# A change to a kernel

A Trainium2 kernel in raw Bass. Each change is traced through the code before it is run; then its result is given, and at the end why.

## The inputs

From the reference program:

~~~python
kernel_name = 'mk_gps_d4_gnn_r16_1f8160'
~~~

The reference program's inputs, by name, type and shape:

~~~text
x: float32 [3125, 256]
src: int32 [50000]
dst: int32 [50000]
edge_weight: float32 [50000]
L0_gnn_W: float32 [256, 256]
L0_gnn_att_src: float32 [4, 64]
L0_gnn_att_dst: float32 [4, 64]
L0_gnn_bias: float32 [256]
L0_gnn_gamma: float32 [256]
L0_gnn_beta: float32 [256]
L0_mix_w_qkv: float32 [256, 768]
L0_mix_b_qkv: float32 [768]
L0_mix_kln_g: float32 [32]
L0_mix_kln_b: float32 [32]
L0_mix_vln_g: float32 [32]
L0_mix_vln_b: float32 [32]
L0_mix_w1: float32 [256, 256]
L0_mix_b1: float32 [256]
L0_mix_w2: float32 [256, 256]
L0_mix_b2: float32 [256]
L0_ffn_gate_w: float32 [256, 8]
L0_ffn_gate_b: float32 [8]
L0_ffn_W1: float32 [8, 256, 512]
L0_ffn_b1: float32 [8, 512]
L0_ffn_W2: float32 [8, 512, 256]
L0_ffn_b2: float32 [8, 256]
L1_gnn_c1_w1: float32 [256, 256]
L1_gnn_c1_b1: float32 [256]
L1_gnn_c1_w2: float32 [256, 256]
L1_gnn_c1_b2: float32 [256]
L1_gnn_c1_g: float32 [256]
L1_gnn_c1_b: float32 [256]
L1_gnn_bn1_g: float32 [256]
L1_gnn_bn1_b: float32 [256]
L1_gnn_c2_w1: float32 [256, 256]
L1_gnn_c2_b1: float32 [256]
L1_gnn_c2_w2: float32 [256, 256]
L1_gnn_c2_b2: float32 [256]
L1_gnn_c2_g: float32 [256]
L1_gnn_c2_b: float32 [256]
L1_gnn_bn2_g: float32 [256]
L1_gnn_bn2_b: float32 [256]
L1_mix_W_qkv: float32 [256, 384]
L1_mix_W_out: float32 [128, 256]
L1_mix_b_out: float32 [256]
L1_ffn_Wg: float32 [256, 8]
L1_ffn_bg: float32 [8]
L1_ffn_bias: float32 [8]
L1_ffn_W1: float32 [8, 256, 512]
L1_ffn_b1: float32 [8, 512]
L1_ffn_W2: float32 [8, 512, 256]
L1_ffn_b2: float32 [8, 256]
L2_gnn_W: float32 [256, 256]
L2_gnn_att_src: float32 [8, 32]
L2_gnn_att_dst: float32 [8, 32]
L2_gnn_bias: float32 [256]
L2_gnn_gamma: float32 [256]
L2_gnn_beta: float32 [256]
L2_mix_W_qkv: float32 [256, 768]
L2_mix_b_qkv: float32 [768]
L2_mix_W_out: float32 [256, 256]
L2_mix_b_out: float32 [256]
L2_ffn_attention_mask: float32 [8, 1, 1, 256]
L2_ffn_wr: float32 [256, 1]
L2_ffn_br: float32 [1]
L2_ffn_w1: float32 [256, 1024]
L2_ffn_b1: float32 [1024]
L2_ffn_w2: float32 [1024, 256]
L2_ffn_b2: float32 [256]
L3_gnn_W1: float32 [256, 512]
L3_gnn_b1: float32 [512]
L3_gnn_W2: float32 [512, 512]
L3_gnn_b2: float32 [512]
L3_gnn_W3: float32 [512, 256]
L3_gnn_b3: float32 [256]
L3_mix_wq: float32 [256, 256]
L3_mix_wk: float32 [256, 256]
L3_mix_wv: float32 [256, 256]
L3_mix_wo: float32 [256, 256]
L3_mix_bo: float32 [256]
L3_mix_ln_k_g: float32 [64]
L3_mix_ln_k_b: float32 [64]
L3_mix_ln_v_g: float32 [64]
L3_mix_ln_v_b: float32 [64]
L3_ffn_Wr: float32 [256, 8]
L3_ffn_br: float32 [8]
L3_ffn_ln_g: float32 [8, 256]
L3_ffn_ln_b: float32 [8, 256]
L3_ffn_W1: float32 [8, 256, 1024]
L3_ffn_b1: float32 [8, 1024]
L3_ffn_W2: float32 [8, 1024, 256]
L3_ffn_b2: float32 [8, 256]
~~~

## The kernel

This version passes the check below. Parts that the changes do not touch are left out, as marked.

~~~python
import numpy as np
import concourse.bass as bass
from concourse import mybir
from contextlib import ExitStack
F32 = mybir.dt.float32
BF16 = mybir.dt.bfloat16
U16 = mybir.dt.uint16
I32 = mybir.dt.int32
ALU = mybir.AluOpType
ACT = mybir.ActivationFunctionType
AX = mybir.AxisListType.X
N, D, E = 3125, 256, 50000
P, T = 125, 25
# ... lines 14 to 34 left out
    def of(self, *key):
        name, v = self.steps.get(key, ("none", 1))
        return self.sem(name), v
    def last(self, name):
        return self.sem(name), self.value[name]
class Banks:
# ... lines 41 to 43 left out
    def restart(self):
        self.n, self.held = 0, [None] * 8
    def clear(self):
        self.held = [None] * 8
    def take(self, *key, lo=0, hi=8):
        self.n += 1
        i = lo + self.n % (hi - lo)
        before, self.held[i], self.where[key] = self.held[i], key, i
        return self.aps[i], before
    def of(self, *key):
        return self.aps[self.where.get(key, 0)]
class Count:
    def __call__(self, *a, **k):
        return self
    matmul = transpose = activation = tensor_copy = tensor_tensor = tensor_scalar = tensor_reduce = __call__
    scalar_tensor_tensor = tensor_tensor_reduce = tensor_tensor_scan = reciprocal = bn_stats = bn_aggr = __call__
    memset = iota = affine_select = dma_start = indirect_dma_start = drain = wait_ge = then_inc = __call__
    def value_load(self, *a, **k):
        return 0
def bcast(v, n, k=1):
    s = list(v.shape)
    return v.unsqueeze(k).broadcast_to(s[:k] + [n] + s[k:])
def rows(v, n):
    return v.rearrange("(t p) f -> p t f", p=n)
def program(nc, inp, out):
    ctx = ExitStack()
    book = Book(lambda name: ctx.enter_context(nc.semaphore(name)))
    put, land, of, last = book.put, book.land, book.of, book.last
    arena = ctx.enter_context(nc.sbuf_tensor("arena", [128, WORDS], F32))
    banks = Banks([ctx.enter_context(nc.psum_tensor(f"bank{i}", [128, 512], F32)) for i in range(8)])
    def at(off, *dims, p=P, dt=F32):
        n = int(np.prod(dims))
        words = n if dt in (F32, I32) else (n + 1) // 2
        assert off + words <= WORDS, (off, words)
        v = arena[0:p, off:off + words]
        if dt != F32:
            v = v.bitcast(dt)
            v = v[:, 0:n]
        if len(dims) == 2:
            v = v.rearrange("p (a b) -> p a b", a=dims[0])
        elif len(dims) == 3:
            v = v.rearrange("p (a b c) -> p a b c", a=dims[0], b=dims[1])
        return v
    def dd(name, shape, dt=F32):
        return nc.dram_tensor(name, shape, dt, kind="Internal").ap()
    def vec_n(name):
        src = inp[name] if len(inp[name].shape) == 1 else inp[name].rearrange("a b -> (a b)")
        return src.partition_broadcast(P)
    def mat(src):
        return src.rearrange("(k p) f -> p k f", p=128)
    def vec_t(sp, dst, src):
        return sp.dma_start(dst, src.rearrange("(k p) -> p k", p=128), allow_slow_non_contiguous=True)
    def rest(e, k):
        e.drain().then_inc(book.sem("rest"), 1)
        e.wait_ge(book.sem("rest"), 5 * k)
        return k
    X0, XN0, S0 = 0, 6400, 12800
    K0 = 49700
    Q0 = K0 - 4500
    X = at(X0, T, D)
    XN = at(XN0, T, D)
    XT = at(S0, 2, N, p=128)
    ident = at(K0, 128, p=128)
    ones = at(K0 + 128, 128, p=128)
    iota8 = at(K0 + 256, 8)
    bmask32 = at(K0 + 264, 128, p=128)
    bmask64 = at(K0 + 392, 128, p=128)
    tri = at(K0 + 520, 125)
    SM = K0 + 645
    st6 = at(SM, T, 6)
    mv = at(SM + 150, T, 2)
    rs = at(SM + 200, T)
    rs2 = at(SM + 225, T)
    PV = SM + 250
    SLOTS, NT = 250, 32
    upper = at(PV, P)
    k250 = at(PV + 125, T)
    kj = at(PV + 150, NT)
    kti = at(PV + 182, NT, dt=I32)
    XS = dd("XS", [SLOTS * NT, D])
# ... lines 124 to 129 stand in the diff
        e.memset(ones, 1.0).then_inc(*put("const"))
        e.memset(upper, 1.0).then_inc(*put("const"))
        e.memset(bmask32, 1.0).then_inc(*put("const"))
        e.memset(bmask64, 1.0).then_inc(*put("const"))
        e.wait_ge(*last("const"))
        e.affine_select(out=ident, in_=ident, compare_op=ALU.not_equal, fill=1.0, base=0, pattern=[[-1, 128]],
                        channel_multiplier=1).then_inc(*put("const"))
        e.affine_select(out=tri, in_=ones[0:P, 0:P], compare_op=ALU.is_gt, fill=0.0, base=0, pattern=[[-1, P]],
                        channel_multiplier=1).then_inc(*put("const"))
        e.affine_select(out=upper, in_=upper, compare_op=ALU.is_gt, fill=0.0, base=0, pattern=[[1, P]],
                        channel_multiplier=-1).then_inc(*put("const"))
        for m, c in ((bmask32, 32), (bmask64, 64)):
            v = m.rearrange("p (b c) -> p b c", c=c)
            e.affine_select(out=v, in_=v, compare_op=ALU.is_ge, fill=0.0, base=0, pattern=[[-c, 128 // c], [0, c]],
                            channel_multiplier=1).then_inc(*put("const"))
            e.wait_ge(*last("const"))
            e.affine_select(out=v, in_=v, compare_op=ALU.is_ge, fill=0.0, base=c - 1,
                            pattern=[[c, 128 // c], [0, c]], channel_multiplier=-1).then_inc(*put("const"))
        for e8 in range(8):
            e.memset(iota8[:, e8:e8 + 1], float(8 - e8)).then_inc(*put("const"))
        e.iota(kti, pattern=[[1, NT]], base=0, channel_multiplier=0).then_inc(*put("const", "consts"))
    def consts_dve(e):
        e.wait_ge(*of("consts"))
        e.tensor_copy(kj, kti).then_inc(*put("const_v"))
        e.wait_ge(*last("const_v"))
        e.tensor_scalar(k250, kj[:, 0:T], 250.0, None, ALU.mult).then_inc(*put("const_v"))
    def consts_sp(e):
        e.dma_start(X, rows(inp["x"], P)).then_inc(*land("x", "x"))
        e.wait_ge(*of("x"))
    def clear_sp(e):
        e.dma_start(XS.rearrange("(a p) f -> p a f", p=P), bcast(zeros, 2 * NT)).then_inc(*land("clear", "clear"))
        e.wait_ge(*of("clear"))
    HALVES = ((0, 13), (13, 25))
    def norm_tiles_dve(e, g, src, dst, by=None):
        for i, (t0, t1) in enumerate(HALVES):
            for t in range(t0, t1):
                if by:
                    e.wait_ge(*of(*by(t)))
                ins = e.bn_stats(st6[:, t, :], src[:, t, :])
            ins.then_inc(*put("norm_v"))
            e.wait_ge(*last("norm_v"))
            for t in range(t0, t1):
                ins = e.bn_aggr(mv[:, t, :], st6[:, t, :])
            ins.then_inc(*put("norm_v"))
            e.wait_ge(*last("norm_v"))
            e.tensor_scalar(rs2[:, t0:t1], mv[:, t0:t1, 1], 1e-5, None, ALU.add).then_inc(*put("norm_v", g, "var", i))
            e.wait_ge(*of(g, "std", i))
            e.reciprocal(rs[:, t0:t1], rs[:, t0:t1]).then_inc(*put("norm_v"))
            e.wait_ge(*last("norm_v"))
            e.scalar_tensor_tensor(out=rs2[:, t0:t1], in0=mv[:, t0:t1, 0], scalar=-1.0, in1=rs[:, t0:t1],
                                   op0=ALU.mult, op1=ALU.mult).then_inc(*put("norm_v", g, "coef", i))
            for t in range(t0, t1):
                if t % 2 == 0:
                    e.tensor_scalar(dst[:, t, :], src[:, t, :], mv[:, t, 0:1], rs[:, t:t + 1], ALU.subtract,
                                    ALU.mult).then_inc(*put("norm_v", g, "tile", t))
    def norm_tiles_act(e, g, src, dst):
        for i, (t0, t1) in enumerate(HALVES):
            e.wait_ge(*of(g, "var", i))
            e.activation(rs[:, t0:t1], rs2[:, t0:t1], ACT.Sqrt).then_inc(*put("norm_s", g, "std", i))
            e.wait_ge(*of(g, "coef", i))
            for t in range(t0, t1):
                if t % 2:
                    e.activation(dst[:, t, :], src[:, t, :], ACT.Identity, bias=rs2[:, t:t + 1],
                                 scale=rs[:, t:t + 1]).then_inc(*put("norm_s", g, "tile", t))
    def turn_pe(e, g, src, ready):
        for c, (n0, w) in enumerate(CH):
            for kk in range(2):
                ps, before = banks.take(g, "turned", c, kk)
                if before:
                    e.wait_ge(*of(*before))
                for i in range(w // P):
                    t = n0 // P + i
                    if kk == 0:
                        e.wait_ge(*of(*ready(t)))
                    ins = e.transpose(ps[:, i * P:(i + 1) * P], src[:, t, kk * 128:(kk + 1) * 128], ident[0:P, 0:P])
                ins.then_inc(*put("turn_p", g, "turn", c, kk))
    def turn_dve(e, g, dst):
        for c, (n0, w) in enumerate(CH):
            e.wait_ge(*of(g, "turn", c, 0))
            e.tensor_copy(dst[:, 0, n0:n0 + w], banks.of(g, "turned", c, 0)[:, 0:w]).then_inc(
# ... lines 210 to 543 left out
        ps, before = banks.take(g, "ctx")
# ... lines 545 to 672 left out
        ps, before = banks.take(g, "norms")
# ... lines 674 to 707 left out
        def take(x, dst):
            for t in range(T):
                if t % 2:
                    e.wait_ge(*of(g + x, "mm", t))
                    if x == "v":
                        e.wait_ge(*of(g, "turn", len(CH) - 1, 1))
                    e.activation(dst[:, t, :], banks.of(g + x, "out", t)[0:P, 0:D], ACT.Copy).then_inc(
                        *put("mix_s", g + x, "out", t))
# ... lines 716 to 749 left out
        def take(x, dst, f):
            for t in range(T):
                if t % 2 == 0:
                    e.wait_ge(*of(g + x, "mm", t))
                    if x == "v" and t == 0:
                        e.wait_ge(*of(g, "turn", len(CH) - 1, 1))
                    e.tensor_tensor(dst[:, t, :], banks.of(g + x, "out", t)[0:P, 0:D], m2b[:, f:f + D],
                                    ALU.add).then_inc(*put("mix_v", g + x, "out", t))
# ... lines 758 to 893 left out
    def moe_pool(e, m):
# ... lines 895 to 909 left out
        for t in range(T):
            for i in range(2):
                if n > 7:
                    e.wait_ge(*of(g, "added", n - 8))
# ... lines 914 to 919 left out
        ps, before = banks.take(g, "logits")
# ... lines 921 to 1020 left out
    def moe_dve(e, m):
# ... lines 1022 to 1024 left out
        ps = banks.of(g, "logits")[0:P, 0:200].rearrange("p (t e) -> p t e", e=8)
# ... lines 1026 to 1104 left out
        for t in range(T):
            for i in range(2):
# ... lines 1107 to 1111 left out
                ins.then_inc(*put("moe_v", g, "added", n))
                if i:
                    book.steps[g, "x", "done", t] = book.steps[g, "added", n]
# ... lines 1115 to 1137 left out
        ps, before = banks.take(g, "w")
        if before:
            e.wait_ge(*of(*before))
        e.wait_ge(*of(g, "loads"))
        for t in range(T):
            for k in range(2):
                ins = e.matmul(ps[0:P, t:t + 1], XT[:, k, t * P:(t + 1) * P], f2wr[:, k:k + 1], start=(k == 0),
                               stop=(k == 1))
        ins.then_inc(*put("half_p", g, "wmm"))
        ps, before = banks.take(g, "wT")
        if before:
            e.wait_ge(*of(*before))
        e.wait_ge(*of(g, "w"))
        e.transpose(ps[0:T, 0:P], f2wN, ident[0:P, 0:P]).then_inc(*put("half_p", g, "wTmm"))
        for ci, (n0, w) in enumerate(CH):
            i = ci % 2
            for oo in range(8):
                ps, before = banks.take(g, "h", ci, oo)
                if before:
                    e.wait_ge(*of(*before))
                for kk in range(2):
                    ins = e.matmul(ps[:, 0:w], f2W1[:, kk, oo * 128:(oo + 1) * 128], XT[:, kk, n0:n0 + w],
                                   start=(kk == 0), stop=(kk == 1))
                ins.then_inc(*put("half_p", g, "hmm", ci, oo))
            for j in range(w // P):
                t = n0 // P + j
                ps, before = banks.take(g, "y", t)
                if before:
                    e.wait_ge(*of(*before))
                for kk in range(8):
                    if j == 0:
                        e.wait_ge(*of(g, "h", ci, kk))
                    ins = e.matmul(ps[0:P, 0:D], f2H[i][:, kk, j * P:(j + 1) * P], f2W2[:, kk, :], start=(kk == 0),
                                   stop=(kk == 7))
                ins.then_inc(*put("half_p", g, "ymm", t))
    def l2_ffn_act(e):
        g = "f2"
        for ci, (n0, w) in enumerate(CH):
            for oo in range(8):
                e.wait_ge(*of(g, "hmm", ci, oo))
                if ci > 1 and oo == 0:
                    e.wait_ge(*of(g, "ymm", sum(CH[ci - 2]) // P - 1))
                e.activation(f2H[ci % 2][:, oo, 0:w], banks.of(g, "h", ci, oo)[:, 0:w], ACT.Gelu_apprx_tanh,
                             bias=f2b1[:, oo:oo + 1]).then_inc(*put("half_s", g, "h", ci, oo))
    def l2_ffn_dve(e):
        g = "f2"
        e.wait_ge(*of(g, "wmm"))
        e.wait_ge(*of(g, "loads"))
        e.tensor_scalar(f2wN, banks.of(g, "w")[0:P, 0:T], f2br[:, 0:1], None, ALU.add).then_inc(*put("half_v", g, "w"))
        e.wait_ge(*of(g, "wTmm"))
        e.tensor_copy(f2tmp, banks.of(g, "wT")[0:T, 0:P]).then_inc(*put("half_v", g, "wT"))
        e.memset(f2r, 0.0).then_inc(*put("half_v"))
        e.tensor_tensor(X, X, XN, ALU.add).then_inc(*put("half_v"))
        e.wait_ge(*of(g, "row"))
        n = 0
        for ci, (n0, w) in enumerate(CH):
            t0, t1 = n0 // P, (n0 + w) // P
            for t in range(t0, t1):
                sc, lo, hi = f2wN[:, t:t + 1], t * P, (t + 1) * P
                e.wait_ge(*last("half_v"))
                if t:
                    e.tensor_scalar(f2jk[:, 0:lo], f2row[:, 0:lo], sc, None, ALU.is_ge, ALU.add,
                                    accum_out=f2r[:, 0, t:t + 1]).then_inc(*put("half_v"))
                e.wait_ge(*last("half_v"))
                e.tensor_scalar(f2jk[:, lo:N], f2row[:, lo:N], sc, None, ALU.is_gt, ALU.add,
                                accum_out=f2r[:, 1, t:t + 1]).then_inc(*put("half_v"))
                e.wait_ge(*last("half_v"))
                e.scalar_tensor_tensor(out=f2jk[:, lo:hi], in0=f2row[:, lo:hi], scalar=sc, in1=tri, op0=ALU.is_equal,
                                       op1=ALU.mult, accum_out=f2r[:, 2, t:t + 1]).then_inc(*put("half_v"))
            e.wait_ge(*last("half_v"))
            r0 = f2r[:, 0, t0:t1]
            settle(e, e.tensor_tensor(r0, r0, f2r[:, 1, t0:t1], ALU.add), "half_v")
            settle(e, e.tensor_tensor(r0, r0, f2r[:, 2, t0:t1], ALU.add), "half_v")
            settle(e, e.tensor_scalar(r0, r0, 1560.5, None, ALU.is_lt), "half_v")
            settle(e, e.tensor_tensor(f2cf[:, t0:t1], r0, f2wN[:, t0:t1], ALU.mult), "half_v")
            for t in range(t0, t1):
                y = f2Y[n % 2]
                n += 1
                e.wait_ge(*of(g, "ymm", t))
                settle(e, e.tensor_tensor(y, banks.of(g, "y", t)[0:P, 0:D], f2b2, ALU.add), "half_v", g, "y", t)
                e.scalar_tensor_tensor(out=X[:, t, :], in0=y, scalar=f2cf[:, t:t + 1], in1=X[:, t, :], op0=ALU.mult,
                                       op1=ALU.add).then_inc(*put("half_v", g, "x", "done", t))
# ... lines 1220 to 1226 stand in the diff
    efirst = at(Q0 + 2080, KC, p=128)
    sRf, sRb = at(Q0 + 2496, 512, p=ROWS), at(Q0 + 3008, 512, p=ROWS)
    sB = [at(Q0 + 3520 + ROWS * i, ROWS, p=8) for i in range(4)]
    ncnt, nempty, ndinv = at(Q0 + 3936, T), at(Q0 + 3961, T), at(Q0 + 3986, T)
    J128 = at(Q0 + 4011, 128, p=128)
    eTK = at(Q0 + 4139, KC, p=T, dt=BF16)
    iotaL, iotaP = at(Q0 + 4347, P, p=128), at(Q0 + 4472, 1, p=128)
    J104 = J128[0:ROWS, 128 - ROWS:128]
    VAL = at(42000, NB, 6)
    ADR = at(44400, NB, dt=I32)
    p0 = XN0
    pSI, pDI = at(p0, NB, dt=I32), at(p0 + 400, NB, dt=I32)
    pT, pL, pW = at(p0 + 800, NB), at(p0 + 1200, NB), at(p0 + 1600, NB)
    pONE = at(p0 + 2000, 1, dt=BF16)
    pSLOT, pC1, pC2 = (at(p0 + 2400 + 400 * i, NB) for i in range(3))
    pSLOT_K = at(p0 + 2800, KC, p=128)
    pCS, pNCH, pTOT, pUP, pBASE = (at(p0 + 3600 + 32 * i, T, p=128) for i in range(5))
    pJK = [at(41300 + 250 * i, 4, 125, dt=BF16) for i in range(2)]
    pNT, pIDB = at(p0 + 3928, 125, dt=BF16), at(p0 + 3992, 126, dt=BF16)
    pROW = [at(p0 + 4056 + 250 * i, 4, 125, p=100, dt=BF16) for i in range(2)]
    pTMP = at(p0 + 4600, 5, NB)
    pSEL = at(p0 + 4600, 20, T)
    pST = at(p0 + 6600, NB, T, dt=BF16)
    pHI, pLO = at(p0 + 11600, NB, T, dt=BF16), at(p0 + 16600, NB, T, dt=BF16)
    pHB = at(p0 + 21600, T, NB + 1)
    pSL = [at(p0 + 31640 + 1250 * i, 20, P, dt=BF16) for i in range(2)]
    pLR = [at(p0 + 21600 + 5000 * i, PB, P, dt=BF16) for i in range(2)]
    pTR = [at(p0 + 24100 + 5000 * i, PB, P, p=T, dt=BF16) for i in range(2)]
    pPAD = at(p0 + 31640, KC, 6, p=128)
    REC = dd("REC", [128 * KC, 6])
    LROW, TROW = dd("LROW", [NB, P], BF16), dd("TROW", [NB, P], BF16)
    SLR, STR, DLR = (dd(n, [ROWS, 512], BF16) for n in ("SLR", "STR", "DLR"))
    DSTR = dd("DSTR", [1, 512 * ROWS + 2])
    def prep_pool(e):
        e.iota(iotaL.bitcast(I32), pattern=[[1, P]], base=0, channel_multiplier=0).then_inc(*put("prep_g"))
        e.iota(iotaP.bitcast(I32), pattern=[[1, 1]], base=0, channel_multiplier=1).then_inc(*put("prep_g"))
        e.iota(etidi, pattern=[[1, KC]], base=0, channel_multiplier=0).then_inc(*put("prep_g", "p", "iotas"))
        e.memset(J128, 0.0).then_inc(*put("prep_g"))
        e.wait_ge(*last("prep_g"))
        e.affine_select(out=J128, in_=J128, compare_op=ALU.not_equal, fill=1.0, base=-127, pattern=[[1, 128]],
                        channel_multiplier=1).then_inc(*put("prep_g", "p", "J"))
        for b in range(NB):
            if b % PB == 0:
                e.wait_ge(*of("p", "address", b // PB))
                if b == 0:
                    e.wait_ge(*of("p", "padded"))
            if b > 7:
                e.wait_ge(*of("p", "moved", b - 8))
            e.indirect_dma_start(out=REC[:, :], out_offset=bass.IndirectOffsetOnAxis(ap=ADR[:, b:b + 1], axis=0),
                                 in_=VAL[:, b, :], in_offset=None).then_inc(*land("sort%d" % (b % 8), "p", "moved", b))
        for i in range(8):
            e.wait_ge(*of("p", "moved", NB - 1 - i))
    def prep_sp(e):
        e.dma_start(pDI, inp["dst"].rearrange("(p b) -> p b", b=NB)).then_inc(*land("edges"))
        e.dma_start(pSI, inp["src"].rearrange("(p b) -> p b", b=NB)).then_inc(*land("edges"))
        e.dma_start(pW, inp["edge_weight"].rearrange("(p b) -> p b", b=NB)).then_inc(
            *land("edges", "p", "edges"))
        e.wait_ge(*of("p", "pad"))
        e.dma_start(REC.rearrange("(p k) c -> p (k c)", p=128), pPAD.rearrange("p k c -> p (k c)")).then_inc(
            *land("prep_pad", "p", "padded"))
        for i, (dst, key) in enumerate(((LROW, "lrow"), (TROW, "trow"))):
            e.wait_ge(*of("p", key))
            e.dma_start(dst.rearrange("(q r) c -> r q c", r=100), pROW[i]).then_inc(*land("prep_rows", "p", "rows"))
        e.wait_ge(*of("p", "rows"))
        e.wait_ge(*of("p", "split"))
        for i in range(NB // PB):
            if i > 1:
                e.wait_ge(*of("p", "pairsmm", 10 * i - 11))
            e.dma_start(pLR[i % 2], LROW[i * PB:(i + 1) * PB, :].partition_broadcast(P)).then_inc(*land("prep_b%d" % (i % 2)))
            e.dma_start(pTR[i % 2], TROW[i * PB:(i + 1) * PB, :].partition_broadcast(T)).then_inc(
                *land("prep_b%d" % (i % 2), "p", "piece", i))
    def prep_pe(e):
        e.wait_ge(*of("p", "tl"))
        for i, src in enumerate((pL, pT)):
            ps, before = banks.take("p", ("lrow", "trow")[i])
            if before:
                e.wait_ge(*of(*before))
            for q in range(4):
                ins = e.transpose(ps[0:100, q * 125:(q + 1) * 125], src[:, q * 100:(q + 1) * 100], ident[0:P, 0:P])
            ins.then_inc(*put("prep_p", "p", "rowmm", i))
# ... lines 1307 to 1322 left out
        def ranks(n):
            i, r = n // 10, n % 10
            if r == 0:
                ps, before = banks.take("p", "rank", i, lo=6, hi=8)
# ... lines 1327 to 1333 left out
        for n in range(NB // 4):
# ... lines 1335 to 1337 left out
            if q == 0:
                ps, before = banks.take("p", "sel", 2 * i + c, hi=6)
# ... lines 1340 to 1347 left out
            ps, before = banks.take("p", "pairs", n, hi=6)
# ... lines 1349 to 1380 left out
    def prep_dve(e):
# ... lines 1382 to 1420 left out
        settle(e, e.tensor_scalar(pNCH, pNCH, MAGIC, None, ALU.add), "prep_v")
        settle(e, e.tensor_scalar(pNCH, pNCH, MAGIC, None, ALU.subtract), "prep_v")
# ... lines 1423 to 1432 left out
        for t0 in range(0, T, 5):
            q = pHB[:, t0:t0 + 5, 0:NB]
            hi, lo = (v[:, :, t0:t0 + 5].rearrange("p b t -> p t b") for v in (pHI, pLO))
            settle(e, e.tensor_scalar(pTMP, q, HUGE, None, ALU.add), "prep_v")
            settle(e, e.tensor_scalar(hi, pTMP, HUGE, None, ALU.subtract), "prep_v")
            settle(e, e.tensor_tensor(lo, q, hi, ALU.subtract), "prep_v", "p", "split")
# ... lines 1439 to 1446 left out
        for i in range(NB // PB):
# ... lines 1448 to 1459 left out
            settle(e, e.tensor_scalar(c1, c1, MAGIC, None, ALU.add), "prep_v")
            settle(e, e.tensor_scalar(c1, c1, MAGIC, None, ALU.subtract), "prep_v")
            settle(e, e.scalar_tensor_tensor(out=s, in0=c1, scalar=-128.0, in1=s, op0=ALU.mult, op1=ALU.add), "prep_v")
            settle(e, e.scalar_tensor_tensor(out=s, in0=s, scalar=float(KC), in1=c1, op0=ALU.mult, op1=ALU.add), "prep_v")
# ... lines 1464 to 1471 left out
        settle(e, e.tensor_scalar(eTK, etid[0:T, :], iotaP[0:T, :], None, ALU.is_equal), "prep_v", "p", "tiles")
    r0 = XN0
    rREC = at(r0, KC, 6, p=128)
    rDST, rPREV, rNEXT = (at(r0 + 2496 + 512 * i, 512, p=ROWS) for i in range(3))
    rROW = [at(r0 + 4032 + 256 * i, 512, p=ROWS, dt=BF16) for i in range(3)]
    rNEb = at(r0 + 4800, KC, p=128)
# ... lines 1478 to 1509 left out
            if before:
                e.wait_ge(*of(*before))
            e.wait_ge(*of("o", key + "row"))
            for g in range(4):
                ins = e.transpose(ps[:, g * ROWS:(g + 1) * ROWS], src[:, g * 128:(g + 1) * 128], ident[0:ROWS, 0:ROWS])
            ins.then_inc(*put("order_p", "o", key + "mm"))
        ps, before = banks.take("o", "rb")
        if before:
            e.wait_ge(*of(*before))
        e.wait_ge(*of("o", "neb"))
        for g in range(4):
            ins = e.matmul(ps[0:ROWS, (3 - g) * 128:(4 - g) * 128], rNEb.rearrange("p (r g) -> p g r", g=4)[:, g, :], J128,
                           start=True, stop=True)
        ins.then_inc(*put("order_p", "o", "rbmm"))
        e.wait_ge(*of("o", "ends"))
        ps, before = banks.take("o", "ends2")
        if before:
            e.wait_ge(*of(*before))
        for i in range(4):
            ins = e.matmul(ps[0:8, i * ROWS:(i + 1) * ROWS], rB[i], ident[0:ROWS, 0:ROWS] if i < 2 else J104, start=True,
                           stop=True)
        ins.then_inc(*put("order_p", "o", "endsmm"))
    def order_act(e):
        for i in range(3):
            e.wait_ge(*of("o", "rowmm", i))
            e.activation(rROW[i], banks.of("o", "row", i)[0:ROWS, :], ACT.Copy).then_inc(*put("order_s", "o", "row", i))
    def order_dve(e):
        e.memset(rEDGE[:, 0:1], -7.0).then_inc(*put("order_v"))
        e.memset(rEDGE[:, 1:2], -9.0).then_inc(*put("order_v", "o", "edge"))
        e.wait_ge(*of("o", "rec"))
        e.tensor_copy(eidx, rREC[:, :, 0]).then_inc(*put("order_v"))
        e.tensor_copy(edl, rREC[:, :, 1]).then_inc(*put("order_v"))
        e.tensor_copy(ew, rREC[:, :, 2]).then_inc(*put("order_v"))
        e.wait_ge(*of("o", "rowmm", 3))
        e.tensor_copy(rDST, banks.of("o", "row", 3)[0:ROWS, :]).then_inc(*put("order_v", "o", "row", 3))
        e.wait_ge(*of("o", "near"))
        e.wait_ge(*last("order_v"))
        e.tensor_tensor(rPREV, rDST, rPREV, ALU.not_equal).then_inc(*put("order_v", "o", "firstrow"))
        e.tensor_tensor(rNEXT, rDST, rNEXT, ALU.not_equal).then_inc(*put("order_v", "o", "nebrow"))
        e.wait_ge(*last("order_v"))
        e.tensor_scalar(sRf, rPREV, -BIG, None, ALU.mult).then_inc(*put("order_v"))
        for key, dst in (("first", efirst), ("neb", rNEb)):
            e.wait_ge(*of("o", key + "mm"))
            e.tensor_copy(dst.rearrange("p (r g) -> p g r", g=4), banks.of("o", key)[:, 0:KC].rearrange(
                "p (g r) -> p g r", g=4)).then_inc(*put("order_v", "o", key))
        e.wait_ge(*of("o", "rbmm"))
        settle(e, e.tensor_scalar(sRb, banks.of("o", "rb")[0:ROWS, :], -BIG, None, ALU.mult), "order_v", "o", "rb")
        for i, src in enumerate((sRf, sRb)):
            e.tensor_copy(rB[2 * i], src[:, 0:1].broadcast_to([ROWS, 8])).then_inc(*put("order_v"))
            settle(e, e.tensor_reduce(rB[2 * i + 1][:, 0:1], src, AX, ALU.min), "order_v")
            settle(e, e.tensor_copy(rB[2 * i + 1][:, 1:8], rB[2 * i + 1][:, 0:1].broadcast_to([ROWS, 7])), "order_v", "o",
                   "ends")
        e.memset(sRf[:, 0:1], -BIG).then_inc(*put("order_v"))
        e.memset(sRb[:, 0:1], -BIG).then_inc(*put("order_v"))
        e.wait_ge(*of("o", "endsmm"))
        for i in range(4):
            e.tensor_copy(sB[i], banks.of("o", "ends2")[0:8, i * ROWS:(i + 1) * ROWS]).then_inc(
                *put("order_v", "o", "ends2"))
    RING, SRING = 6, 4
    PASSES = []
    class Pass:
        def __init__(self, g, table, width, acc, ring, weight=None, factor=None, extra=None):
            self.g, self.table, self.width, self.acc0 = g, table, width, acc
            self.weight, self.factor, self.extra = weight, factor, extra
            self.heads = 0 if factor is None else factor.shape[2]
            self.full = width + self.heads
            self.G = [at(ring + i * self.full, self.full, p=128) for i in range(RING)]
            self.S = [at(ring + RING * self.full + i * P, P, p=128) for i in range(SRING)]
            self.acc = at(acc, T, self.full)
            self.end = ring + RING * self.full + SRING * P
    def pass_begin_dve(e, m):
        e.memset(m.acc, 0.0).then_inc(*put("pass_v"))
        e.tensor_scalar(etidi, etid, float(m.full), None, ALU.mult).then_inc(*put("pass_v"))
    def pass_pool(e, m, ready=None):
        if ready:
            e.wait_ge(*of(*ready))
        for k in range(KC):
            if k >= RING:
                e.wait_ge(*of(m.g, "summed", k - RING))
            e.indirect_dma_start(out=m.G[k % RING][:, 0:m.width], out_offset=None, in_=m.table[:, :],
# ... lines 1590 to 1597 stand in the diff
            if m.heads:
                e.wait_ge(*of(m.g, "extra", k))
                e.wait_ge(*of(m.g, "weighed", k))
            else:
                e.wait_ge(*of(m.g, "rows", k))
            e.matmul(ps[0:P, 0:m.full], m.S[k % SRING], m.G[k % RING], start=True, stop=True).then_inc(
                *put("pass_p", m.g, "summed", k))
    def pass_act(e, m):
        for k in range(KC):
            if k >= RING:
                e.wait_ge(*of(m.g, "summed", k - RING))
            e.activation(m.G[k % RING][:, m.width:m.full], m.extra[:, k, :], ACT.Copy).then_inc(
                *put("pass_s", m.g, "extra", k))
    def pass_dve(e, m):
        offs = []
        def onehot(k):
            if k < KC:
                if k >= SRING:
                    e.wait_ge(*of(m.g, "summed", k - SRING))
                if m.weight is None:
                    ins = e.tensor_scalar(m.S[k % SRING], iotaL, edl[:, k:k + 1], None, ALU.is_equal)
                else:
                    ins = e.tensor_scalar(m.S[k % SRING], iotaL, edl[:, k:k + 1], m.weight[:, k:k + 1], ALU.is_equal,
                                          ALU.mult)
                ins.then_inc(*put("pass_v", m.g, "onehot", k))
        def weigh(k):
            c = m.width // m.heads
            v = m.G[k % RING][:, 0:m.width].rearrange("p (h c) -> p h c", c=c)
            e.wait_ge(*of(m.g, "rows", k))
            e.tensor_tensor(v, v, bcast(m.factor[:, k, :], c, 2), ALU.mult).then_inc(*put("pass_v", m.g, "weighed", k))
        def add(k):
            if k % 16 == 0:
                offs[:] = [0] * 16 if e is count else nc.values_load_multi_w_load_instructions(
                    etidi[0:1, k:k + 16], engines=(mybir.EngineType.DVE,), min_val=0, max_val=(T - 1) * m.full,
                    skip_runtime_bounds_check_because="a tile's number, 0 to 24, times the width of a tile")[1]
            o = arena[0:P, bass.ds(offs[k % 16] + m.acc0, m.full)]
            e.wait_ge(*of(m.g, "summed", k))
            e.wait_ge(*last("pass_v"))
            e.tensor_tensor(o, banks.of(m.g, "added", k)[0:P, 0:m.full], o, ALU.add).then_inc(*put("pass_v", m.g, "added", k))
        e.wait_ge(*last("pass_v"))
        onehot(0)
        onehot(1)
        for k in range(KC + 1):
            onehot(k + 2)
            if m.heads and k < KC:
                weigh(k)
            if k:
                add(k - 1)
        e.wait_ge(*last("pass_v"))
    class Gat:
        def __init__(self, g, pre, H, C, eps):
            self.g, self.pre, self.H, self.C, self.eps = g, pre, H, C, eps
            self.table = dd("TAB" + g, [N, H * (C + 1)])
            o = S0 + 6250
            self.h1 = at(o, T, H, C + 1)
            o += 6600
            self.asN, self.adN, self.slN, self.tmp = (at(o + i * 200, H, T) for i in range(4))
            self.hi, self.mid, self.lo = ([at(o + 800 + 100 * (3 * i + j), H, T, dt=BF16) for i in range(3)]
                                          for j in range(3))
            self.sl2 = at(o + 1700, H, T)
            o += 1900
            self.W, self.att = at(o, 2, D, p=128), [at(o + 512 + 256 * i, D) for i in range(2)]
            self.bi, self.ga, self.be = (at(o + 256 * i, D) for i in range(3))
            o += 1024
            assert o <= 28600
            B = 28600
            self.tmpN = at(B, T, D)
            self.dt = at(16000, 6 * H, P, p=T, dt=BF16)
            self.as3 = [at(8000 + 100 * j, H * T, dt=BF16) for j in range(3)]
            self.big = at(8300, H * T, p=T, dt=BF16)
            self.adx = at(B, KC, 2 * H, 3, p=P, dt=BF16)
            self.pieces = [[at(38600 + 3072 * i + 1024 * j, 2048, p=(P, P, T)[j], dt=BF16) for j in range(3)]
                           for i in range(2)]
            self.as_ = at(8404, KC, H, p=128)
            self.ds_ = at(11732, KC, 2 * H, p=128)
            self.F = [at(B + 4096 * i, H, 512, p=ROWS) for i in range(2)]
            self.back = at(11732, H, KC, p=128)
            self.ends = [at(B + 8192 + 8 * i, H, p=ROWS) for i in range(4)]
            self.endT = [at(B + 8232 + ROWS * i, ROWS, p=H) for i in range(4)]
            self.ex, self.fm = at(38500, KC, H, p=128), at(41828, KC, H, p=128)
            assert 41828 + KC * H <= Q0
            self.run = Pass(g, self.table, H * (C + 1), B, 6400, factor=self.ex, extra=self.fm)
            assert self.run.end <= S0, self.run.end
            self.out = at(XN0, T, D)
            self.node = [at(12900 + 200 * i, T, H) for i in range(4)]
    gats = [Gat("a0", "L0_gnn", 4, 64, 1e-16), Gat("a2", "L2_gnn", 8, 32, 0.0)]
    def source_sp(e, a):
        e.dma_start(a.W, mat(inp[a.pre + "_W"])).then_inc(*land("gat_w"))
        e.dma_start(a.att[0], vec_n(a.pre + "_att_src")).then_inc(*land("gat_w"))
        e.dma_start(a.att[1], vec_n(a.pre + "_att_dst")).then_inc(*land("gat_w", a.g, "loads"))
# ... lines 1688 to 1723 left out
    def logits_sp(e, a):
        for i in range(KC // 16):
# ... lines 1726 to 1730 left out
    def logits_pe(e, a):
# ... lines 1732 to 1734 left out
        for q in range(6 * H // 6):
# ... lines 1736 to 1739 left out
            for u in range(6):
                j, s = (6 * q + u) // 3, u % 3
                src = (a.hi, a.mid, a.lo)[s][1 + j // H][:, j % H, :]
# ... lines 1743 to 1745 left out
        for n in range(6 * H):
# ... lines 1747 to 1751 left out
            e.matmul(ps[0:P, 0:KC], a.dt[:, n, :], eTK, start=True, stop=True).then_inc(*put("logit_p", a.g, "adxmm", n))
# ... lines 1753 to 1755 left out
        for i in range(KC // 16):
# ... lines 1757 to 1780 left out
    def logits_act(e, a):
        H = a.H
        for n in range(6 * H):
            if n % 2:
                e.wait_ge(*of(a.g, "adxmm", n))
                e.activation(a.adx[:, :, n // 3, n % 3], banks.of(a.g, "adx", n)[0:P, 0:KC], ACT.Copy).then_inc(
                    *put("logit_s", a.g, "adx", n))
    def logits_dve(e, a):
        H, HT = a.H, a.H * T
        settle(e, e.tensor_copy(pIDB2[:, 0:P], ident[0:P, 0:P]), "logit_v")
        for i, src in enumerate((a.asN, a.adN, a.slN)):
            settle(e, e.tensor_copy(a.hi[i], src), "logit_v")
            settle(e, e.tensor_tensor(a.tmp, src, a.hi[i], ALU.subtract), "logit_v")
            settle(e, e.tensor_copy(a.mid[i], a.tmp), "logit_v")
            settle(e, e.tensor_tensor(a.lo[i], a.tmp, a.mid[i], ALU.subtract), "logit_v", a.g, "parts")
        for s in range(3):
            e.tensor_copy(a.as3[s], (a.hi, a.mid, a.lo)[s][0].rearrange("p h t -> p (h t)")).then_inc(*put("logit_v"))
# ... lines 1798 to 1803 left out
        for n in range(6 * H):
            if n % 2 == 0:
                e.wait_ge(*of(a.g, "adxmm", n))
                e.tensor_copy(a.adx[:, :, n // 3, n % 3], banks.of(a.g, "adx", n)[0:P, 0:KC]).then_inc(
                    *put("logit_v", a.g, "adx", n))
        per = 512 // HT - (1 if H == 4 else 0)
        def hots(i):
            if i < KC // 16:
# ... lines 1812 to 1816 left out
        for i in range(KC // 16):
# ... lines 1818 to 1835 left out
    def largest_pe(e, a):
# ... lines 1837 to 1879 left out
        for h in range(H):
# ... lines 1881 to 1884 left out
            e.matmul(ps[:, 0:KC], J128, a.back[:, h, :], start=True, stop=True).then_inc(*put("big_p", a.g, "turnmm", h))
    def largest_act(e, a):
# ... lines 1887 to 1890 left out
        for h in range(a.H):
            e.wait_ge(*of(a.g, "colmm", 1, h))
            e.activation(a.back[:, h, :], banks.of(a.g, "col", 1, h)[:, 0:KC], ACT.Copy).then_inc(
# ... lines 1894 to 1896 left out
    def largest_dve(e, a):
# ... lines 1898 to 1926 left out
        for h in range(H):
            e.wait_ge(*of(a.g, "colmm", 0, h))
            e.tensor_copy(a.fm[:, :, h].rearrange("p (r g) -> p g r", g=4), banks.of(a.g, "col", 0, h)[:, 0:KC].rearrange(
                "p (g r) -> p g r", g=4)).then_inc(*put("big_v", a.g, "col", 0, h))
        e.wait_ge(*last("big_v"))
        for h in range(H):
            e.wait_ge(*of(a.g, "turnmm", h))
            f = a.fm[:, :, h].rearrange("p (r g) -> p g r", g=4)
            e.tensor_tensor(f, banks.of(a.g, "turned", h)[:, 0:KC].rearrange("p (g r) -> p g r", g=4), f, ALU.max).then_inc(
# ... lines 1936 to 2022 left out
    def conv_pe(e, g, src, wa, wb, bias, ready=None):
# ... lines 2024 to 2026 left out
        lin_n_pe(e, g, src, 2, wa, D, range(T), bias=bias[0:1, :], sem="conv_p")
        pass_pe(e, c1pass[g])
        e.wait_ge(*of(g, "added", KC - 1))
# ... lines 2030 to 2584 left out
~~~

## The check

Each version is built for the chip and then run in the instruction-level simulator with its race detector on. The run must end, and the outputs must be finite and agree with the reference within bounds. A version can fail by a data race, a semaphore race, a deadlock, NaN or inf, wrong values, a read of memory that it has not written, or a refusal by the build. The simulator fills memory that was never written with NaN and refuses most reads of bytes that still belong to an earlier tile. The race detector takes semaphore waits and drains, with what follows from them, as order. Queue order serves between TensorE's matmuls and transposes, except in the row-tile case below; on another engine it does not order a compute instruction's write after an earlier compute instruction's read, whatever the distance. It also counts as data races, when nothing orders them, two engines on one PSUM bank and 32-partition quadrant, reads included; two matmuls from different row tiles of one tiling mode into one bank and quadrant; and two Pool instructions in which different Q7 cores both read or both write the same 16 partitions, the cores being counted from each operand's start partition. A wait on an engine's compute instruction covers its earlier compute instructions. Most reads of SBUF or PSUM bytes last written under another tensor's name are refused, padding included.

## Change 1, to the kernel above

~~~diff
--- before.py
+++ after.py
@@ -124,6 +124,7 @@
     YS = dd("YS", [SLOTS * NT, D])
     ROW = dd("ROW", [T, P])
     zeros = at(41000, D)
+    MAGIC = 12582912.0
     def consts_pool(e):
         e.memset(zeros, 0.0).then_inc(*put("const"))
         e.memset(ident, 0.0).then_inc(*put("const"))
@@ -1220,7 +1221,6 @@
     KC = 416
     NB, PB = 400, 40
     ROWS = KC // 4
-    MAGIC = 12582912.0
     HUGE = 3221225472.0
     eidx, edl, ew = at(Q0, KC, p=128, dt=I32), at(Q0 + 416, KC, p=128), at(Q0 + 832, KC, p=128)
     etid, etidi = at(Q0 + 1248, KC, p=128), at(Q0 + 1664, KC, p=128, dt=I32)
@@ -1590,8 +1590,13 @@
                                  in_offset=bass.IndirectOffsetOnAxis(ap=eidx[:, k:k + 1], axis=0)).then_inc(
                 *land("pass_g%d" % (k % RING), m.g, "rows", k))
     def pass_pe(e, m):
+        idle, before = banks.take(m.g, "idle", lo=7, hi=8)
+        if before:
+            e.wait_ge(*of(*before))
         for k in range(KC):
-            ps, before = banks.take(m.g, "added", k)
+            if m.width < 512:
+                e.matmul(idle[0:T, 0:KC], eTK[:, 0:T], eTK, start=True, stop=True)
+            ps, before = banks.take(m.g, "added", k, hi=7)
             if before:
                 e.wait_ge(*of(*before))
             e.wait_ge(*of(m.g, "onehot", k))
~~~

### Trace

1. The diff, in order.
 - Hunk 1 adds `MAGIC = 12582912.0` beside `zeros`.
 - Hunk 2 removes the same line beside `NB, PB`.
 - Hunk 3, in `pass_pe`, takes one bank under key `(m.g, "idle")` with `lo=7, hi=8`. It waits for the previous holder and, where `m.width < 512`, adds a matmul from `eTK` into `idle[0:T, 0:KC]` on each of 416 trips. It also narrows the "added" takes to `hi=7`. No semaphore increment is added.

2. MAGIC. Could a use come before its binding, or see another value? The printed uses are in `prep_dve`, a nested function of `program`. The value is identical and is bound earlier than before. `HUGE` stays. Nothing changes here.

3. The new matmul's operands. `eTK` is `at(Q0 + 4139, KC, p=T, dt=BF16)`: 25 partitions, 416 bf16, 208 words, ending at Q0+4347 where `iotaL` starts. Stationary is [25, 25], moving is [25, 416], and the output is 25 partitions by 416 fp32 = 1664 bytes, inside one 2 KiB bank. Both inputs are bf16 in SBUF. `prep_dve` writes `eTK` under "tiles", and `logits_pe` already uses it as a moving operand. The rest of the ordering between phases is in left-out lines. The operands are legal.

4. Does the idle matmul collide in PSUM? `take(..., lo=7, hi=8)` gives `i = 7 + n % 1 = 7`. The "added" takes give `0 + n % 7`, banks 0 to 6. Bank 7 is therefore touched only by PE during the pass. The Trainium skill's PSUM page makes two engines on one bank and quadrant an error. The previous reader of bank 7 is waited for by `if before: e.wait_ge(*of(*before))`, so entry is ordered. All idle matmuls share one row-tile position, and PE writes land in issue order. No race appears inside the pass.

5. The "added" ring, run by hand. Suppose n is 100 after the idle take. Then k=0 has n=101, bank 3; k=1 bank 4; k=7 is bank 3 again, with before=`(g,"added",0)`. DVE increments exactly that key in `add(k)` through `put("pass_v", m.g, "added", k)`. At k=200 the wait is for added 193; at k=415 it is for added 408. DVE's `add(k-1)` follows `onehot(k+2)`, whose own wait is on summed k-2, and with seven banks PE runs at most seven ahead. No cycle arises there. `banks.of(m.g, "added", k)` reads the bank recorded in `where`, so DVE follows the new numbering.

6. What does the idle take leave behind? `take` stores `self.held[7] = (m.g, "idle")`. Because the loop uses `hi=7`, nothing in the pass replaces it: after k=415, held[7] is still `(m.g, "idle")`. In the passing code that slot ended holding some `(g, "added", k)` key, which DVE increments.

7. Who signals `(m.g, "idle")`? The protocol is that a take's key is also the key of the releasing `put`, or of a `book.steps` entry copied from one: "added" by DVE, `"h", ci, oo` by ACT, `"y", t` by DVE. The added matmul carries no `then_inc`, and no printed `put` names "idle". For a missing key, `of` returns `self.steps.get(key, ("none", 1))`, a wait for semaphore "none" to reach 1. No printed line increments "none".

8. Does a later take meet it? Any default take cycles `n % 8`, so bank 7 comes up within eight takes; it then gets before=`(g, "idle")` and PE waits on "none" >= 1. A second `pass_pe` also starts at bank 7. Only `clear` or `restart` removes the entry, and whether `clear` runs after each pass is in left-out lines. In `conv_pe` the pass is followed at once by `e.wait_ge(*of(g, "added", KC - 1))`, a PE wait for the finished sum. This suggests PE goes on to use the aggregate, with `wb` still unused in the printed lines; that would take banks. No clear stands between those printed lines, and the old keys needed none.

9. If PE stops on "none", the engines waiting for its later results, and every `rest` count of 5*k, stop too. Neither wrong values nor a race would come first, since the idle product is never read and step 4 found no race inside the pass.

10. Weighing: operands, bank separation and the ring close. The one open fault is the unsignalled holder of bank 7, met at the first default take that reaches it without a clear. The forecast is a hang, with the doubt resting on unseen `clear` calls.

Verdict before the run: it deadlocks (chance of passing: 27 in 100).

### Result

The version deadlocked.

~~~text
DeadlockException: Deadlock detected!
simulate(): machine quiescent with 12 timeline(s) still parked — deadlock:
  Core 0: PE is stuck at I-12576 (EventSemaphore, just before kernel.py:2052): none (Sem101) is 0 and must be >= 1. Nothing found on this core adds to it.
  Core 0: SP is stuck at I-99623 (EventSemaphore, just before kernel.py:2012): conv_v (Sem143) is 28 and must be >= 50. DVE I-51464 (TensorCopy, kernel.py:2067) would add 1, but DVE is stuck at it; 93 more instructions would add to it.
  Core 0: PL is stuck at I-89599 (Memset, kernel.py:2026): conv_p (Sem112) is 27 and must be >= 51. PE I-12579 (Matmult, kernel.py:2052) would add 1, but comes 2 instructions after I-12576, where PE is stuck; 103 more instructions would add to it.
  Core 0: ACT is stuck at I-33960 (Activation, kernel.py:2082): conv_p (Sem112) is 27 and must be >= 28. PE
~~~

## Trying a fix

Steps 6 to 8 found it: PE, stuck at I-12576 on `none` (Sem101), 0 of 1, meets `(m.g, "idle")`, which nothing signals. The SP, PL and ACT waits likely follow. One repair leaves bank 7 a signalled key; "added" KC - 1 is later than every idle matmul.

~~~diff
--- before.py
+++ after.py
@@ -1608,4 +1608,5 @@
             e.matmul(ps[0:P, 0:m.full], m.S[k % SRING], m.G[k % RING], start=True, stop=True).then_inc(
                 *put("pass_p", m.g, "summed", k))
+        banks.held[7] = m.g, "added", KC - 1
     def pass_act(e, m):
         for k in range(KC):
~~~

The next take of bank 7 waits for the last add, which waits for the last summed matmul, queued behind every idle matmul. DVE's add needs nothing later from PE, so no cycle forms, and no semaphore count changes. The wait also orders a later matmul from another row tile. The remaining risk is a second fault in left-out lines after the first stuck wait, such as `eTK` being overwritten before a later pass. Chance of passing: 85 in 100.

The patched version passed the check.

The run confirms that a signalled key in `held[7]` ends the hang; a chip did not run the patched version. The patch cures the fault but adds more order than needed: the next take of bank 7 waits for DVE's last add, though DVE never reads the idle product. `conv_pe` already waits for that add, so there the wait adds nothing. No idle matmul is given up. The doubt about `eTK` was a guess at left-out lines; the run showed no such fault.

## Why change 1 failed

The code decides this: the key given to `banks.take` must also be the key of a `put`, or of a `book.steps` entry copied from one, or be replaced or cleared in `held` before the next take of that bank. Before the change, bank 7 ended the pass under an "added" key, which DVE signals. A chip would hang too, by the code: the semaphore is never raised (not run).

The trace in hindsight. Steps 6 and 7 decided it. One phrase in step 8 is false: "Only `clear` or `restart` removes the entry"; a later `take` of bank 7 also overwrites it, though it hands the key back as `before`, so the finding stands. Step 8 rested on unseen `clear` calls and on a guess that PE takes banks after the pass; the result, with the patch that passed, settles that a take did reach the stale key. That take, just before `kernel.py:2052`, stands in left-out lines, and the message names the semaphore `none`, not the key. The patched version's pass showed no second fault.

To carry over. When a change takes a slot from a bookkeeping ring like this one, check that its key is also incremented somewhere, or is replaced or cleared in the ring before the next take of that slot, since a missing key here becomes a wait on a semaphore that nothing raises.
